# A change to a kernel

A Trainium2 kernel in raw Bass. Each change is traced through the code before it is run; then its result is given, and at the end why.

## The inputs

From the reference program:

~~~python
kernel_name = 'mk_seq_postln_d1_jaxref_r4_4be0c8'
_drawn_inputs = setup_inputs
def setup_inputs(seed: int=0):
    np.random.seed(seed)
    _w = jnp.asarray
    def _L0_attn_setup():
        import jax, jax.numpy as jnp
        import numpy as np
        D_MODEL = 256
        NHEAD = 16
        WIN = 128
        key = jax.random.key(seed)
        k0, k1, k2 = jax.random.split(key, 3)
        B, S = (4, 1024)
        x = jax.random.normal(k0, (B, S, D_MODEL), dtype=jnp.float32)
        Wqkv = jax.random.normal(k1, (D_MODEL, 3 * D_MODEL), dtype=jnp.float32) * 0.02
        bqkv = jnp.zeros((3 * D_MODEL,), dtype=jnp.float32)
        Wout = jax.random.normal(k2, (D_MODEL, D_MODEL), dtype=jnp.float32) * 0.02
        bout = jnp.zeros((D_MODEL,), dtype=jnp.float32)
        return {'x': x, 'Wqkv': Wqkv, 'bqkv': bqkv, 'Wout': Wout, 'bout': bout}
    _L0_attn_in = _L0_attn_setup()
    def _L0_ffn_setup():
        import jax, jax.numpy as jnp
        import numpy as np
        EPS = 1e-05
        def _quantize(W):
            gamma = jnp.mean(jnp.abs(W))
            return jnp.clip(jnp.round(W / (gamma + EPS)), -1.0, 1.0)
        key = jax.random.key(seed)
        k_x, k_w1, k_b1, k_w2, k_b2 = jax.random.split(key, 5)
        n_embd = 256
        d_ff = 4 * n_embd
        B, S = (4, 1024)
        bound1 = 1.0 / np.sqrt(n_embd)
        bound2 = 1.0 / np.sqrt(d_ff)
        x = jax.random.normal(k_x, (B, S, n_embd), dtype=jnp.float32)
        W1 = jax.random.uniform(k_w1, (d_ff, n_embd), jnp.float32, -bound1, bound1)
        b1 = jax.random.uniform(k_b1, (d_ff,), jnp.float32, -bound1, bound1)
        W2 = jax.random.uniform(k_w2, (n_embd, d_ff), jnp.float32, -bound2, bound2)
        b2 = jax.random.uniform(k_b2, (n_embd,), jnp.float32, -bound2, bound2)
        return {'x': x, 'W1': W1, 'b1': b1, 'W2': W2, 'b2': b2}
    _L0_ffn_in = _L0_ffn_setup()
    _d = {'L0_attn_x': _L0_attn_in['x'], 'L0_attn_Wqkv': _L0_attn_in['Wqkv'], 'L0_attn_bqkv': _L0_attn_in['bqkv'], 'L0_attn_Wout': _L0_attn_in['Wout'], 'L0_attn_bout': _L0_attn_in['bout'], 'L0_ffn_W1': _L0_ffn_in['W1'], 'L0_ffn_b1': _L0_ffn_in['b1'], 'L0_ffn_W2': _L0_ffn_in['W2'], 'L0_ffn_b2': _L0_ffn_in['b2']}
    _x0 = _d['L0_attn_x']
    _d['L0_attn_x'] = jax.random.normal(jax.random.fold_in(jax.random.key(seed), 1), (16, 512, 256), dtype=_x0.dtype)
    del _x0
    return _d
def setup_inputs(seed=0):
    import zlib
    import numpy as np
    out = dict(_drawn_inputs(seed))
    spreads = {'L0_attn_bqkv': (0.0, 0.1), 'L0_attn_bout': (0.0, 0.1)}
    factors = {'L0_attn_Wqkv': 8.0, 'L0_ffn_b1': 21.92, 'L0_ffn_b2': 64.0}
    for name, (base, spread) in spreads.items():
        noise = np.random.default_rng([zlib.crc32(name.encode()), seed]).standard_normal(out[name].shape)
        drawn = base * np.exp(spread * noise) if base else spread * noise
        out[name] = jnp.asarray(drawn.astype(out[name].dtype))
    for name, factor in factors.items():
        out[name] = (out[name] * factor).astype(out[name].dtype)
    return out
~~~

## The kernel

This version passes the check below. Parts that the changes do not touch are left out, as marked.

~~~python
from contextlib import ExitStack
import concourse.bass as bass
from concourse import mybir
F32 = mybir.dt.float32
F32R = mybir.dt.float32r
ALU = mybir.AluOpType
ACT = mybir.ActivationFunctionType
P = 128
B, S, D = 16, 512, 256
H, DH, W = 16, 16, 128
FF = 1024
NB = S // W
KC = D // P
FC = FF // P
QUADS = H // 4
TB = S // P
EPS = 1e-5
SCALE = 1.0 / 16.0
MASKED = -1e30
CONSTANTS = 8
PCOL = {1: (0, 384, 0, 384), 2: (768, 384, 128, 384), 3: (1536, 512, 256, 256), 0: (1792, 512, 0, 256)}
PW = 2560
SIDE = [
    [("qk", 0), "nmt", "pva", "pvb", "ut", ("vp", 0), ("ot", 0), ("ot", 1), ("qk", 1), ("qk", 2), ("op", 0),
     ("op", 1)],
    [("ln1", 0), ("ln1", 1), ("ln1", 2), ("vp", 1), "nmt", ("ln1", 3), "pva", "pvb", ("x1", 0), ("x1", 1),
     ("x1", 2), ("x1", 3), ("qk", 3), ("x1t", 0), ("x1t", 1), "ut", ("f1", 0, 0)],
    [("f1", 0, 1), ("xs", 0), ("f1", 0, 2), ("f1", 0, 3), ("xs", 1), "pva", "nmt", "pvb", ("f2", 0), "ut",
     ("f1", 1, 0)],
    [("f1", 1, 1), "nmt", "xr", ("ln2", 0), ("ln2", 1), ("f1", 1, 2), "pva", "pvb", ("f1", 1, 3), "ut", ("f2", 1),
     ("ln2", 2), ("ln2", 3)],
]
COST = {"qk": (3072, 6), "vp": (3072, 12), "op": (3072, 12), "ut": (1024, 4), "ot": (1024, 4), "x1t": (1024, 4),
        "nmt": (256, 1), "f1": (2560, 10), "f2": (8192, 32), "pva": (3200, 2), "pvb": (3200, 2)}
UNITS = 12
BLOCKS = ((1,), (2,), (3, 0))
N_MAX = 3
SCORES_AT = (0.72, 0.88)
MAXIMA_AT = (0.36, 0.88)
LAG = {"ln1": 1, "ln2": 1, "qk": 1, "ot": 1, "x1t": 0, "f1": 0, "op": 1, "ut": 0, "f2": 1}
N_SHARED = 6 - N_MAX
USES_BANK = {"pva", "ut", "qk", "ot", "op", "vp", "x1t", "f1", "f2", "nmt"}
POST = {"ot", "op", "ln1", "x1", "x1t", "f1", "f2", "ln2"}
def name_of(step):
    return step if isinstance(step, str) else step[0]
def banks():
    out, n = {}, 0
    for v in range(QUADS):
        for step in SIDE[v]:
            if name_of(step) in USES_BANK:
                out[(v, step)] = n % N_SHARED
                n += 1
        out[(v, "pvb")] = out[(v, "pva")]
    return out
NEEDS = {"ot": "ut", "op": "ot", "f1": "x1t", "f2": "f1"}
# ... lines 56 to 62 left out
        at, slot = 0, []
# ... lines 64 to 70 left out
BANK = banks()
WOVEN = weave()
def stages(at):
    if at is None:
        return True, True, True, True
    return 0 <= at < B, 1 <= at <= B, 0 <= at + 1 < B, 0 <= at + 2 < B
def row_of(v, step, at):
    attn, post, nxt, nxt2 = stages(at)
    name = name_of(step)
    if name in POST:
        return (-1, None) if post else None
    if name in ("qk", "vp"):
        return (1, None) if nxt else None
    if name == "xs":
        return (2, None) if nxt2 else None
    if name == "xr":
        return (0, None) if attn else None
    if name == "nmt":
        if v < 3:
            return (0, v + 1) if attn else None
        return (1, 0) if nxt else None
    if v == 0:
        return (-1, 3) if post else None
    return (0, v - 1) if attn else None
def max_quad(v, at):
    attn, _, nxt, _ = stages(at)
    if v < 2:
        return (0, v + 2) if attn else None
    return (1, v - 2) if nxt else None
def dve_order(v):
    out, late, maxima = [], [], 0
    def due(now):
        while late and late[0][0] <= now:
            out.append(("side", late.pop(0)[1]))
# ... lines 105 to 113 left out
        after = late[-1][0] + 1 if late and name_of(late[-1][1]) == name_of(step) in ("ln1", "ln2") else 0
# ... lines 115 to 118 left out
def steps(eng, step):
    for at in (-2, -1, 0, 1):
        step(at, at)
    with eng.Fori(2, B - 2) as b:
        step(b, None)
    for at in (B - 2, B - 1, B):
        step(at, at)
def in_register(eng, count):
    if isinstance(count, int):
        return count
    reg = eng.alloc_register()
    eng.reg_mov(reg, count)
    return eng.snap(reg)
def postln_layer(nc, xT, x, wqkv, bqk, bv, wout, bout, w1T, b1, w2T, b2, out):
    ctx = ExitStack()
    with ctx:
        def sb(name, shape, dt=F32):
            return ctx.enter_context(nc.sbuf_tensor(name, shape, dt))
        def sem(name):
            return ctx.enter_context(nc.semaphore(name))
        WQKV = [sb("wqkv_hi", [P, KC, 3 * D], F32R), sb("wqkv_lo", [P, KC, 3 * D], F32R)]
        WOUT = [sb("wout_hi", [P, KC, D], F32R), sb("wout_lo", [P, KC, D], F32R)]
        W1Q = sb("w1q", [P, KC, FF], F32R)
        W2Q = sb("w2q", [P, FC, D], F32R)
        B1 = sb("b1_rows", [2, FF], F32R)
        ONES2 = sb("ones_rows", [2, S // 2], F32R)
        BQK = sb("bqk", [P, 4])
        BV = sb("bv_cols", [P, KC])
        BOUT = sb("bout_rep", [P, D])
        B2 = sb("b2_rep", [P, D])
        IDN = sb("identity", [P, P])
        ONES = sb("ones", [P, P])
        BAND = sb("band", [P, 3 * W])
        XRAW = sb("x_raw", [P, KC, S])
        XT = [sb("xT_hi", [P, KC, S], F32R), sb("xT_lo", [P, KC, S], F32R)]
        QK = [[sb(f"qk{j}_hi", [P, S], F32R), sb(f"qk{j}_lo", [P, S], F32R)] for j in range(4)]
        SQ = sb("q_stack", [P, 8, S], F32R)
        SK = sb("k_stack", [P, 8, S], F32R)
        VN = sb("v_next", [P, TB, D])
        VAUG = sb("v_aug", [P, QUADS, TB, 4, 32])
        PR = sb("probs", [P, 2, 2, PW])
        U = sb("u", [P, S])
        RC = sb("recip", [P, TB * 4])
        ON = sb("o_norm", [P, TB, D])
        OT = [sb("oT_hi", [P, KC, S], F32R), sb("oT_lo", [P, KC, S], F32R)]
        Y = sb("y", [P, TB, D])
        X1 = sb("x1", [P, TB, D])
        X1T = [sb("x1T_hi", [P, KC, S], F32R), sb("x1T_lo", [P, KC, S], F32R)]
        HID = [sb("hid_hi", [P, FC, S // 2], F32R), sb("hid_lo", [P, FC, S // 2], F32R)]
        RMAX = sb("rmax", [P, 4, NB])
        NM = sb("neg_max", [P, 2, 4, NB])
        NMT = sb("neg_maxT", [8 * NB, 2, W], F32R)
        ST = sb("ln_stats", [P, TB, 6])
        MV1 = sb("ln1_mv", [P, TB, 2])
        MV2 = sb("ln2_mv", [P, TB, 2])
        VE = sb("var_eps", [P, TB])
        HALF = sb("minus_half", [P, TB])
        RS1 = sb("ln1_rstd", [P, TB])
        NEG1 = sb("ln1_neg_mean", [P, TB])
        NMR1 = sb("ln1_neg_mean_rstd", [P, TB])
        RS2 = sb("ln2_rstd", [P, TB])
        ABS = sb("abs_sums", [P, 3])
        THR = sb("thresholds", [P, 4])
        def bank(name):
            return ctx.enter_context(nc.psum_tensor(name, [P, 512], F32))
        PST = [bank("st_a"), bank("st_b")]
        PMX = [bank(f"mx{i}") for i in range(N_MAX)]
        PG = [bank(f"shared{n}") for n in range(N_SHARED)]
        FLAT = "p c n -> p (c n)"
        PRF = PR[:, 1].rearrange("p g w -> p (g w)")
        HALF_W = KC * FF // 2
        WQRAW = PRF[:, 0:KC * 3 * D].rearrange("p (c n) -> p c n", c=KC)
        WORAW = PRF[:, KC * 3 * D:KC * 4 * D].rearrange("p (c n) -> p c n", c=KC)
# ... lines 192 to 195 left out
        QTMP = X1T[0][:, :, :].rearrange(FLAT)
        QUANTISED = [(1, 0), (1, 1), (0, 1), (0, 0)]
        s_wq = sem("wqkv_in")
        s_w1 = sem("w1_in")
        s_w2 = sem("w2_in")
        s_small = sem("bqk_bv_in")
        s_const = sem("constants")
        s_blank = sem("blank_constants")
        s_dconst = sem("threshold_steps")
        s_wo = sem("wout_b1_in")
        s_b2 = sem("bout_b2_in")
        s_b1 = sem("b1_lo_in")
        s_abs = sem("abs_sums_done")
        s_gam = sem("abs_totals_full")
# ... lines 210 to 212 left out
        s_quant = sem("weights_quantised")
# ... lines 214 to 222 left out
        s_stk = [sem(f"stack_in{v}") for v in range(4)]
        s_mxf = sem("max_scores_full")
        s_mxr = sem("max_read")
# ... lines 226 to 228 left out
        s_nmt = sem("neg_maxT_done")
        s_nmin = [sem(f"neg_max_in{v}") for v in range(4)]
        s_stf = sem("scores_full")
# ... lines 232 to 243 left out
        s_opf = sem("out_proj_full")
# ... lines 245 to 255 left out
        s_f1f = sem("ffn1_full")
# ... lines 257 to 267 left out
        def _(sp):
            sp.dma_start(WQRAW, wqkv.rearrange("(c p) n -> p c n", p=P)).then_inc(s_wq, 16)
            sp.dma_start(BQK[:, :], bqk).then_inc(s_small, 16)
            sp.dma_start(BV[:, :], bv).then_inc(s_small, 16)
            def more_weights():
                for k in range(2):
                    sp.dma_start(W1RAW[k], w1T[P * k:P * k + P]).then_inc(s_w1, 16)
                w2_place = PRF[:, W2AT:W2AT + 2 * HALF_W].rearrange("p (c n) -> p c n", c=FC)
                sp.dma_start(w2_place, w2T.rearrange("(c p) n -> p c n", p=P)).then_inc(s_w2, 16)
                sp.dma_start(WORAW, wout.rearrange("(c p) n -> p c n", p=P)).then_inc(s_wo, 16)
                sp.dma_start(B1R, b1[None, :]).then_inc(s_wo, 16)
                sp.dma_start(BOUT[:, :], bout[None, :].to_broadcast([P, D])).then_inc(s_b2, 16)
                sp.dma_start(B2[:, :], b2[None, :].to_broadcast([P, D])).then_inc(s_b2, 16)
            def stack(r, v, first):
                c, ih = v // 2, v % 2
                sp.wait_ge(s_qkh, 4 * r + 2 * c + 2)
                sp.wait_ge(s_qkl, 4 * r + 2 * c + 2)
                if not first:
                    sp.wait_ge(s_stf, 12 * (4 * r - 4 + v) + 12)
                half = slice(64 * ih, 64 * ih + 64)
                heads = slice(4 * ih, 4 * ih + 4)
                for dst, j, terms in ((SQ, 2 * c, (0, 1, 0)), (SK, 2 * c + 1, (0, 0, 1))):
                    for t, part in enumerate(terms):
                        rows = slice(64 * c + 16 * t, 64 * c + 16 * t + 16)
                        sp.dma_start(dst[rows, heads, :].bitcast(F32), QK[j][part][half, :].bitcast(F32)).then_inc(s_stk[v], 16)
            def step(b, at):
                attn, post, nxt, nxt2 = stages(at)
                if nxt2:
                    if at != -2:
                        sp.wait_ge(s_xl, b + 2)
                    sp.dma_start(XRAW[:, :, :], xT[bass.ds(b + 2, 1)].rearrange("a (c p) t -> p (a c) t", p=P)) \
                        .then_inc(s_x, 16)
                if at == -2:
                    more_weights()
                    sp.wait_ge(s_const, CONSTANTS)
                if at == 0:
                    sp.wait_ge(s_wsplit_l, 3)
                    sp.dma_start(B1[1:2, :].bitcast(F32), Y[0:1, :, :].rearrange("p t d -> p (t d)")) \
                        .then_inc(s_b1, 16)
                for v in range(QUADS):
                    if v == 0 and attn:
                        stack(b, 3, at == 0)
# ... lines 310 to 313 left out
                    if v == 2 and attn:
                        if at == 0:
                            sp.wait_ge(s_b1, 16)
                        else:
                            sp.wait_ge(s_x1, 4 * b)
                        sp.dma_start(Y[:, :, :], x[bass.ds(b, 1)].rearrange("a (t p) d -> p (a t) d", p=P)) \
                            .then_inc(s_xr, 16)
                    q = row_of(v, "nmt", at)
                    if q is not None:
                        r, vq = b + q[0], q[1]
                        sp.wait_ge(s_nmt, 4 * r + vq + 1)
                        c, ih = vq // 2, vq % 2
                        rows = SQ[64 * c + 48:64 * c + 50, 4 * ih:4 * ih + 4, :].bitcast(F32)
                        sp.dma_start(rows.rearrange("a g (n q) -> a (g n) q", n=NB), NMT[:, vq % 2].bitcast(F32)).then_inc(s_nmin[vq], 16)
                if post:
                    store(b, 1)
            def store(b, hf):
                sp.wait_ge(s_o, 4 * (b - 1) + 2 * hf + 2)
                sp.dma_start(out[bass.ds(b - 1, 1), 256 * hf:256 * hf + 256].rearrange("a (t p) d -> p (a t) d", p=P),
                             X1[:, 2 * hf:2 * hf + 2, :]).then_inc(s_od, 16)
            steps(sp, step)
            sp.wait_ge(s_od, 32 * B)
        @block.tensor
        def _(pe):
            pe.wait_ge(s_const, CONSTANTS)
            pe.wait_ge(s_wsplit_h, 1)
            pe.wait_ge(s_wsplit_l, 1)
            def weight_totals():
                pe.wait_ge(s_abs, 3)
                pe.matmul(PMX[0][:, 0:2], ONES[:, :], ABS[:, 0:2], start=True, stop=False)
                pe.matmul(PMX[0][:, 0:1], ONES[:, :], ABS[:, 2:3], start=False, stop=True).then_inc(s_gam, 1)
                pe.wait_ge(s_thr, 1)
            reader = [None] * N_SHARED
            def bank_free(n, b):
                if reader[n] is not None:
                    s, per_row, count, dr = reader[n]
                    pe.wait_ge(s, per_row * (b + dr) + count)
                return PG[n]
            def scores(b, v, i, at):
                g, u = i // 3, i % 3
                c, hd = v // 2, 4 * (v % 2) + g
                rows = slice(64 * c, 64 * c + 50)
                if i == 0:
                    pe.wait_ge(s_stk[v], 96 * b + 96)
                    pe.wait_ge(s_nmin[v], 16 * b + 16)
                if not (at == 0 and v == 0 and i < 2):
                    pe.wait_ge(s_exp, 12 * (4 * b + v) + i - 1)
                for m in BLOCKS[u]:
                    _, _, q0, n = PCOL[m]
                    col = n * (m == 0)
                    mm = pe.matmul(PST[i % 2][:, col:col + n], SK[rows, hd, W * m:W * m + W],
                                   SQ[rows, hd, q0:q0 + n], start=True, stop=True)
                mm.then_inc(s_stf, 1)
            def max_scores(r, v, i, first):
                g, u = i // 3, i % 3
                c, hd = v // 2, 4 * (v % 2) + g
                rows = slice(64 * c, 64 * c + 48)
                if i == 0:
                    pe.wait_ge(s_stk[v], 96 * r + 96)
                if not (first and v == 0 and i < N_MAX):
                    pe.wait_ge(s_mxr, 12 * (4 * r + v) + i - N_MAX + 1)
                for m in BLOCKS[u]:
                    _, _, k0, n = PCOL[m]
                    col = n * (m == 0)
                    mm = pe.matmul(PMX[i % N_MAX][:, col:col + n], SQ[rows, hd, W * m:W * m + W],
                                   SK[rows, hd, k0:k0 + n], start=True, stop=True)
                mm.then_inc(s_mxf, 1)
            def split3(ps, lhs, rhs, passed):
                terms = [(a, z, kc) for kc in range(KC) for a, z in ((0, 0), (1, 0), (0, 1))]
                for n, (a, z, kc) in enumerate(terms):
                    passed()
                    mm = pe.matmul(ps, lhs(a, kc), rhs(z, kc), start=(n == 0), stop=(n == len(terms) - 1))
                return mm
            def side_work(v, step, b, dr, vq, at, passed):
# ... lines 388 to 391 left out
                if n is not None:
                    G = PG[n] if name == "pvb" else bank_free(n, b)
                if name == "pva" or name == "pvb":
                    q = 4 * r + vq
                    if name == "pva":
                        pe.wait_ge(s_mask, 2 * q + 2)
                        pe.wait_ge(s_va, q + 1)
                    for m in ((0, 1) if name == "pva" else (2, 3)):
                        passed()
                        col, pitch, q0, width = PCOL[m]
                        for g in range(4):
                            lo = col + pitch * (g % 2)
                            mm = pe.matmul(G[32 * g:32 * g + 32, q0:q0 + width], VAUG[:, vq, m, g, :],
                                           PR[:, vq % 2, g // 2, lo:lo + width], start=(m == 0), stop=(m == 3),
                                           skip_group_check=True)
                    if name == "pvb":
                        mm.then_inc(s_pvf, 1)
                        reader[n] = (s_u, 4, vq + 1, dr)
                elif name == "ut":
                    pe.wait_ge(s_u, 4 * r + vq + 1)
                    for t in range(TB):
                        passed()
                        mm = pe.transpose(G[:, P * t:P * t + P], U[:, P * t:P * t + P], IDN[:, :])
                    mm.then_inc(s_utf, 1)
                    reader[n] = (s_on, 4, vq + 1, dr)
                elif name == "nmt":
                    pe.wait_ge(s_nm, 4 * r + vq + 1)
                    pe.transpose(G[0:8 * NB, 0:W], NM[:, :, :, :].rearrange("p a g n -> p (a g n)"), IDN[:, :]) \
                        .then_inc(s_nmtf, 1)
                    reader[n] = (s_nmt, 4, vq + 1, dr)
                elif name == "qk":
                    j = step[1]
                    if j == 0:
                        pe.wait_ge(s_xh, 2 * r + 2)
# ... lines 426 to 430 left out
                elif name == "vp":
                    i = step[1]
                    for t in (2 * i, 2 * i + 1):
                        mm = split3(G[:, D * (t % 2):D * (t % 2) + D],
                                    lambda a, kc: XT[a][:, kc, P * t:P * t + P],
                                    lambda z, kc: WQKV[z][:, kc, 2 * D:3 * D], passed)
                    mm.then_inc(s_vf, 1)
                    reader[n] = (s_v, 2, i + 1, dr)
                elif name == "ot":
                    i = step[1]
                    pe.wait_ge(s_on, 4 * r + 4)
                    for t in range(TB):
                        passed()
                        mm = pe.transpose(G[:, P * t:P * t + P], ON[:, t, P * i:P * i + P], IDN[:, :])
                    mm.then_inc(s_otf, 1)
                    reader[n] = (s_otl, 2, i + 1, dr)
                elif name == "op":
# ... lines 448 to 453 left out
                    for t in (2 * i, 2 * i + 1):
                        mm = split3(G[:, D * (t % 2):D * (t % 2) + D],
                                    lambda a, kc: OT[a][:, kc, P * t:P * t + P],
                                    lambda z, kc: WOUT[z][:, kc, :], passed)
                    mm.then_inc(s_opf, 1)
                    reader[n] = (s_y, 2, i + 1, dr)
                elif name == "x1t":
                    i = step[1]
                    pe.wait_ge(s_x1, 4 * r + 4)
                    for t in range(TB):
                        passed()
                        mm = pe.transpose(G[:, P * t:P * t + P], X1[:, t, P * i:P * i + P], IDN[:, :])
                    mm.then_inc(s_x1tf, 1)
                    reader[n] = (s_x1l, 2, i + 1, dr)
                elif name == "f1":
# ... lines 469 to 471 left out
                    if first and hf == 0 and p == 0:
                        pe.wait_ge(s_quant, 4)
                        pe.wait_ge(s_wsplit_h, 3)
                        pe.wait_ge(s_b1, 16)
                    for k, f in enumerate((2 * p, 2 * p + 1)):
                        ps = G[:, 256 * k:256 * k + 256]
                        passed()
                        pe.matmul(ps, B1[:, P * f:P * f + P], ONES2[:, :], start=True, stop=False)
                        for kc in range(KC):
                            for a in range(2):
                                passed()
                                mm = pe.matmul(ps, W1Q[:, kc, P * f:P * f + P],
                                               X1T[a][:, kc, 256 * hf:256 * hf + 256],
                                               start=False, stop=(kc == KC - 1 and a == 1))
                    mm.then_inc(s_f1f, 1)
                    reader[n] = (s_hl, 8, 4 * hf + p + 1, dr)
                elif name == "f2":
# ... lines 489 to 491 left out
                    for t in range(2):
                        for f in range(FC):
                            for a in range(2):
                                passed()
                                mm = pe.matmul(G[:, D * t:D * t + D], HID[a][:, f, P * t:P * t + P],
                                               W2Q[:, f, :], start=(f == 0 and a == 0),
                                               stop=(f == FC - 1 and a == 1))
                    mm.then_inc(s_f2f, 1)
                    reader[n] = (s_z, 2, hf + 1, dr)
            def step(b, at):
# ... lines 502 to 509 left out
                        def units(until):
                            for place, kind, i in woven:
                                if places[0] <= place < until:
                                    if kind == "scores" and attn:
                                        scores(b, v, i, at)
                                    elif kind == "max" and q is not None:
                                        max_scores(b + q[0], q[1], i, at == -1)
                            places[0] = until
                        def passed():
                            units(places[0] + 1)
# ... lines 520 to 529 left out
        def _(act):
            act.wait_ge(s_wq, 16)
            act.activation(WQKV[0][:, :, :], WQRAW, ACT.Identity).then_inc(s_wsplit_h, 1)
            def weight_sums(i):
                if i == 0:
                    act.wait_ge(s_w1, 32)
                    for k in range(2):
                        act.activation(W1Q[:, k, :], W1RAW[k], ACT.Abs, accum_out=ABS[:, 2 * k:2 * k + 1]) \
                            .then_inc(s_abs, 1)
                else:
                    act.wait_ge(s_w2, 16)
                    raw = PRF[:, W2AT:W2AT + 2 * HALF_W]
                    act.activation(W2Q[:, :, :].rearrange(FLAT), raw, ACT.Abs, accum_out=ABS[:, 1:2]).then_inc(s_abs, 1)
            def other_weights():
                act.wait_ge(s_wo, 32)
                act.activation(WOUT[0][:, :, :], WORAW, ACT.Identity).then_inc(s_wsplit_h, 1)
                act.activation(B1[0:1, :], B1R, ACT.Identity).then_inc(s_wsplit_h, 1)
            def exp(b, v, i, at):
                q = 4 * b + v
                g, u = i // 3, i % 3
                if i == 0 and not (at == 0 and v < 2):
                    act.wait_ge(s_pvf, q - 1)
                if at == 0 and v == 1 and i == 0:
                    act.wait_ge(s_wsplit_l, 3)
                    act.wait_ge(s_quant, 2)
                first, n = ((0, 384), (768, 384), (1536, 512))[u]
                lo = first + n * (g % 2)
                act.wait_ge(s_stf, 12 * q + i + 1)
                act.activation(PR[:, v % 2, g // 2, lo:lo + n], PST[i % 2][:, 0:n], ACT.Exp, scale=SCALE) \
                    .then_inc(s_exp, 1)
            def side_work(v, step, b, dr, vq, at):
# ... lines 561 to 564 left out
                G = PG[n] if n is not None else None
                if name == "xs":
                    kc = step[1]
                    act.wait_ge(s_x, 16 * r + 16)
                    if not first:
                        act.wait_ge(s_qkf, 4 * r)
                        act.wait_ge(s_vf, 2 * r)
                    act.activation(XT[0][:, kc, :], XRAW[:, kc, :], ACT.Identity).then_inc(s_xh, 1)
                elif name == "qk":
                    j = step[1]
# ... lines 575 to 577 left out
                    if not first:
                        act.wait_ge(s_stk[2 * (j // 2)], 96 * r)
                        act.wait_ge(s_stk[2 * (j // 2) + 1], 96 * r)
                    act.activation(QK[j][0][:, :], G[:, :], ACT.Identity, bias=BQK[:, j:j + 1]) \
                        .then_inc(s_qkh, 1)
                elif name == "vp":
# ... lines 584 to 586 left out
                        act.wait_ge(s_va, 4 * r)
                    act.activation(VN[:, 2 * i:2 * i + 2, :].rearrange("p t d -> p (t d)"), G[:, :],
                                   ACT.Identity).then_inc(s_v, 1)
                elif name == "nmt":
                    q = 4 * r + vq
                    act.wait_ge(s_nmtf, q + 1)
                    if not (first and vq < 2):
                        act.wait_ge(s_nmin[(vq + 2) % 4], 16 * r + (0 if vq < 2 else 16))
                    act.activation(NMT[:, vq % 2], G[0:8 * NB, 0:W], ACT.Identity).then_inc(s_nmt, 1)
                elif name == "pvb":
                    q = 4 * r + vq
                    act.wait_ge(s_pvf, q + 1)
                    if not (first and vq == 0):
                        act.wait_ge(s_utf, q)
                    act.activation(U[:, :], G[:, :], ACT.Identity).then_inc(s_u, 1)
                elif name == "ot":
                    i = step[1]
                    act.wait_ge(s_otf, 2 * r + i + 1)
                    if not first:
                        act.wait_ge(s_opf, 2 * r)
                    act.activation(OT[0][:, i, :], G[:, :], ACT.Identity, bias=BV[:, i:i + 1]).then_inc(s_oth, 1)
                elif name == "x1" and step[1] % 2 == 0:
                    t = step[1]
                    act.wait_ge(s_nmr, 2 * r + 2)
                    if not first:
                        act.wait_ge(s_od, 32 * r)
                    act.activation(X1[:, t, :], Y[:, t, :], ACT.Identity, bias=NMR1[:, t:t + 1],
                                   scale=RS1[:, t:t + 1]).then_inc(s_x1, 1)
                elif name == "x1t":
                    i = step[1]
                    act.wait_ge(s_x1tf, 2 * r + i + 1)
                    if not first:
                        act.wait_ge(s_f1f, 8 * r)
                    act.activation(X1T[0][:, i, :], G[:, :], ACT.Identity).then_inc(s_x1h, 1)
                elif name == "f1":
                    hf, p = step[1], step[2]
                    act.wait_ge(s_f1f, 8 * r + 4 * hf + p + 1)
                    if not (first and hf == 0):
                        act.wait_ge(s_f2f, 2 * r + hf)
# ... lines 626 to 639 left out
                        row = row_of(v, step, at)
                        if row is not None:
                            side_work(v, step, b, *row, at)
            steps(act, step)
        @block.vector
        def _(dve):
            dve.memset(ONES[:, :], 1.0).then_inc(s_const, 1)
            dve.memset(VAUG[:, :, :, :, :], 1.0).then_inc(s_const, 1)
            dve.wait_ge(s_wsplit_h, 1)
            dve.tensor_tensor(WQKV[1][:, :, :], WQRAW, WQKV[0][:, :, :].bitcast(F32), ALU.subtract) \
                .then_inc(s_wsplit_l, 1)
            def other_weights():
                dve.wait_ge(s_wsplit_h, 3)
                dve.tensor_tensor(WOUT[1][:, :, :], WORAW, WOUT[0][:, :, :].bitcast(F32), ALU.subtract) \
                    .then_inc(s_wsplit_l, 1)
                dve.tensor_tensor(Y[0:1, :, :].rearrange("p t d -> p (t d)"), B1R, B1[0:1, :].bitcast(F32),
                                  ALU.subtract).then_inc(s_wsplit_l, 1)
            def thresholds():
                dve.wait_ge(s_gam, 1)
                dve.tensor_scalar(THR[:, 0:2], PMX[0][:, 0:2], 1.0 / (D * FF), EPS, ALU.mult, ALU.add) \
                    .then_inc(s_dconst, 1)
                dve.wait_ge(s_dconst, 1)
                dve.tensor_scalar(THR[:, 2:4], THR[:, 0:2], -0.5, None, ALU.mult).then_inc(s_dconst, 1)
                dve.wait_ge(s_dconst, 2)
                dve.tensor_scalar(THR[:, 0:2], THR[:, 0:2], 0.5, None, ALU.mult).then_inc(s_thr, 1)
            def quantise(n):
                i, k = QUANTISED[n]
                raw = (W1RAW, W2RAW)[i][k]
                ternary = (W1Q, W2Q)[i][:, :, :].rearrange(FLAT)[:, HALF_W * k:HALF_W * (k + 1)]
                dve.wait_ge(s_thr, 1)
                if n > 0:
                    dve.wait_ge(s_quant, n)
                dve.tensor_scalar(QTMP, raw, THR[:, 2 + i:3 + i], None, ALU.is_lt).then_inc(s_dconst, 1)
                dve.wait_ge(s_dconst, 3 + n)
                dve.scalar_tensor_tensor(ternary, raw, THR[:, i:i + 1], QTMP.bitcast(F32), ALU.is_gt,
                                         ALU.subtract).then_inc(s_quant, 1)
# ... lines 676 to 690 left out
            def neg_max(r, v, first):
                q = 4 * r + v
                dve.wait_ge(s_mxr, 12 * q + 12)
                if not (first and v == 0):
                    dve.wait_ge(s_nmtf, q)
                dve.tensor_scalar(NM[:, 0].bitcast(F32R), RMAX[:, :, :], -1.0, None, ALU.mult) \
                    .then_inc(s_nmh, 1)
                dve.wait_ge(s_nmh, q + 1)
                dve.scalar_tensor_tensor(NM[:, 1], RMAX[:, :, :], -1.0, NM[:, 0], ALU.mult,
                                         ALU.subtract).then_inc(s_nm, 1)
            def side_work(v, step, b, dr, vq, at):
# ... lines 702 to 705 left out
                G = PG[n] if n is not None else None
# ... lines 707 to 819 left out
        def _(pool):
            pool.memset(IDN[:, :], 0.0).then_inc(s_blank, 1)
            pool.memset(BAND[:, :], 0.0).then_inc(s_blank, 1)
            pool.wait_ge(s_blank, 2)
            pool.affine_select(out=IDN[:, :], in_=IDN[:, :], compare_op=ALU.not_equal, fill=1.0, base=0,
                               pattern=[[-1, P]], channel_multiplier=1).then_inc(s_const, 1)
            pool.affine_select(out=BAND[:, 0:W], in_=BAND[:, 0:W], compare_op=ALU.is_ge, fill=MASKED, base=0,
                               pattern=[[1, W]], channel_multiplier=-1).then_inc(s_const, 1)
            pool.affine_select(out=BAND[:, 2 * W:3 * W], in_=BAND[:, 2 * W:3 * W], compare_op=ALU.is_ge,
                               fill=MASKED, base=0, pattern=[[-1, W]], channel_multiplier=1) \
                .then_inc(s_const, 1)
            pool.memset(HALF[:, :], -0.5).then_inc(s_const, 1)
            pool.memset(ONES2[:, :].bitcast(F32), 1.0).then_inc(s_const, 1)
            pool.memset(SK[:, :, :].bitcast(F32), 1.0).then_inc(s_const, 1)
            pool.wait_ge(s_const, CONSTANTS)
            def mask(b, v, g):
                count = in_register(pool, 3 * (16 * b + 4 * v + g) + 3)
                pool.wait_ge(s_const, CONSTANTS)
                pool.wait_ge(s_exp, count)
                pr = PR[:, v % 2, g // 2, :]
                inner = pr[:, 0:1536].rearrange("p (m w) -> p m w", w=384)
                outer = pr[:, 1536:2560].rearrange("p (h w) -> p h w", w=512)
                for pr_before, n in ((inner[:, :, 0:W], 4), (outer[:, :, 0:W], 2)):
                    pool.affine_select(out=pr_before, in_=pr_before, compare_op=ALU.is_ge, fill=0.0, base=0,
                                       pattern=[[0, n], [1, W]], channel_multiplier=-1)
                for pr_after, n in ((inner[:, :, 2 * W:3 * W], 4), (outer[:, :, 3 * W:4 * W], 2)):
                    last = pool.affine_select(out=pr_after, in_=pr_after, compare_op=ALU.is_ge, fill=0.0, base=0,
                                              pattern=[[0, n], [-1, W]], channel_multiplier=1)
                last.then_inc(s_mask, 1)
            def v_in_place(r, v, first):
                count = in_register(pool, 4 * (r - 1) + v + 1)
                made = in_register(pool, 2 * r + 2)
                pool.wait_ge(s_const, CONSTANTS)
                pool.wait_ge(s_v, made)
                if not first:
                    pool.wait_ge(s_pvf, count)
                pool.tensor_copy(VAUG[:, v, :, :, 0:DH],
                                 VN[:, :, 64 * v:64 * v + 64].rearrange("p t (g d) -> p t g d", g=4)) \
                    .then_inc(s_va, 1)
            def side_work(v, step, b, dr, vq, at):
                name = name_of(step)
                r = b + dr
# ... lines 862 to 921 left out
def kernel(L0_attn_x, L0_attn_Wqkv, L0_attn_bqkv, L0_attn_Wout, L0_attn_bout, L0_ffn_W1, L0_ffn_b1,
# ... lines 923 to 944 left out
    aps = {n: nc.dram_tensor(f"in_{n}", a.shape, mybir.dt.from_np(a.dtype), kind="ExternalInput").ap()
           for n, a in arrays.items()}
    out = nc.dram_tensor("out", (B, S, D), F32, kind="ExternalOutput").ap()
# ... lines 948 to 951 left out
~~~

## The check

Each version is built for the chip and then run in the instruction-level simulator with its race detector on. The run must end, and the outputs must be finite and agree with the reference within bounds. A version can fail by a data race, a semaphore race, a deadlock, NaN or inf, wrong values, a read of memory that it has not written, or a refusal by the build. The simulator fills memory that was never written with NaN and refuses most reads of bytes that still belong to an earlier tile.

## Change 1, to the kernel above

~~~diff
--- before.py
+++ after.py
@@ -17,21 +17,19 @@
 EPS = 1e-5
 SCALE = 1.0 / 16.0
 MASKED = -1e30
-CONSTANTS = 8
+CONSTANTS = 10
 PCOL = {1: (0, 384, 0, 384), 2: (768, 384, 128, 384), 3: (1536, 512, 256, 256), 0: (1792, 512, 0, 256)}
 PW = 2560
 SIDE = [
-    [("qk", 0), "nmt", "pva", "pvb", "ut", ("vp", 0), ("ot", 0), ("ot", 1), ("qk", 1), ("qk", 2), ("op", 0),
-     ("op", 1)],
+    [("qk", 0), "nmt", "pva", "pvb", "ut", ("vp", 0), ("ot", 0), ("ot", 1), ("qk", 1), ("op", 0), ("op", 1)],
     [("ln1", 0), ("ln1", 1), ("ln1", 2), ("vp", 1), "nmt", ("ln1", 3), "pva", "pvb", ("x1", 0), ("x1", 1),
-     ("x1", 2), ("x1", 3), ("qk", 3), ("x1t", 0), ("x1t", 1), "ut", ("f1", 0, 0)],
-    [("f1", 0, 1), ("xs", 0), ("f1", 0, 2), ("f1", 0, 3), ("xs", 1), "pva", "nmt", "pvb", ("f2", 0), "ut",
-     ("f1", 1, 0)],
-    [("f1", 1, 1), "nmt", "xr", ("ln2", 0), ("ln2", 1), ("f1", 1, 2), "pva", "pvb", ("f1", 1, 3), "ut", ("f2", 1),
-     ("ln2", 2), ("ln2", 3)],
+     ("qk", 2), ("x1", 2), ("x1", 3), "ut", ("qk", 3), ("x1t", 0), ("x1t", 1), ("f1", 0, 0)],
+    [("f1", 0, 1), "nmt", ("f1", 0, 2), "pva", "pvb", ("f1", 0, 3), "ut", ("f2", 0), ("f1", 1, 0)],
+    [("f1", 1, 1), "nmt", ("xs", 0), "xr", ("ln2", 0), ("ln2", 1), ("f1", 1, 2), ("xs", 1), "pva", "pvb",
+     ("f1", 1, 3), "ut", ("f2", 1), ("ln2", 2), ("ln2", 3)],
 ]
 COST = {"qk": (3072, 6), "vp": (3072, 12), "op": (3072, 12), "ut": (1024, 4), "ot": (1024, 4), "x1t": (1024, 4),
-        "nmt": (256, 1), "f1": (2560, 10), "f2": (8192, 32), "pva": (3200, 2), "pvb": (3200, 2)}
+        "nmt": (256, 1), "f1": (2560, 10), "f2": (8192, 32), "pva": (1300, 1), "pvb": (1300, 1)}
 UNITS = 12
 BLOCKS = ((1,), (2,), (3, 0))
 N_MAX = 3
@@ -140,34 +138,35 @@
         WOUT = [sb("wout_hi", [P, KC, D], F32R), sb("wout_lo", [P, KC, D], F32R)]
         W1Q = sb("w1q", [P, KC, FF], F32R)
         W2Q = sb("w2q", [P, FC, D], F32R)
-        B1 = sb("b1_rows", [2, FF], F32R)
-        ONES2 = sb("ones_rows", [2, S // 2], F32R)
+        B1 = sb("b1_rows", [P, FF], F32R)
+        ONES2 = sb("ones_rows", [P, P], F32R)
         BQK = sb("bqk", [P, 4])
         BV = sb("bv_cols", [P, KC])
         BOUT = sb("bout_rep", [P, D])
         B2 = sb("b2_rep", [P, D])
         IDN = sb("identity", [P, P])
-        ONES = sb("ones", [P, P])
+        ONES = ONES2[:, :].bitcast(F32)
         BAND = sb("band", [P, 3 * W])
         XRAW = sb("x_raw", [P, KC, S])
         XT = [sb("xT_hi", [P, KC, S], F32R), sb("xT_lo", [P, KC, S], F32R)]
         QK = [[sb(f"qk{j}_hi", [P, S], F32R), sb(f"qk{j}_lo", [P, S], F32R)] for j in range(4)]
         SQ = sb("q_stack", [P, 8, S], F32R)
-        SK = sb("k_stack", [P, 8, S], F32R)
+        SK = [sb("k_stack_top", [P, 8, S], F32R), sb("k_stack_bottom", [P, 8, S], F32R)]
         VN = sb("v_next", [P, TB, D])
         VAUG = sb("v_aug", [P, QUADS, TB, 4, 32])
         PR = sb("probs", [P, 2, 2, PW])
         U = sb("u", [P, S])
         RC = sb("recip", [P, TB * 4])
         ON = sb("o_norm", [P, TB, D])
-        OT = [sb("oT_hi", [P, KC, S], F32R), sb("oT_lo", [P, KC, S], F32R)]
+        OT = [sb("oT_x1T_hi", [P, KC, S], F32R), sb("oT_x1T_lo", [P, KC, S], F32R)]
+        X1T = OT
         Y = sb("y", [P, TB, D])
         X1 = sb("x1", [P, TB, D])
-        X1T = [sb("x1T_hi", [P, KC, S], F32R), sb("x1T_lo", [P, KC, S], F32R)]
         HID = [sb("hid_hi", [P, FC, S // 2], F32R), sb("hid_lo", [P, FC, S // 2], F32R)]
         RMAX = sb("rmax", [P, 4, NB])
-        NM = sb("neg_max", [P, 2, 4, NB])
-        NMT = sb("neg_maxT", [8 * NB, 2, W], F32R)
+        NMW = sb("neg_max", [P, 72])
+        NM = NMW[:, 0:8 * NB].rearrange("p (a g n) -> p a g n", a=2, g=4)
+        NMT = sb("neg_maxT", [8 * NB, W], F32R)
         ST = sb("ln_stats", [P, TB, 6])
         MV1 = sb("ln1_mv", [P, TB, 2])
         MV2 = sb("ln2_mv", [P, TB, 2])
@@ -177,8 +176,8 @@
         NEG1 = sb("ln1_neg_mean", [P, TB])
         NMR1 = sb("ln1_neg_mean_rstd", [P, TB])
         RS2 = sb("ln2_rstd", [P, TB])
-        ABS = sb("abs_sums", [P, 3])
-        THR = sb("thresholds", [P, 4])
+        SUMS = sb("abs_sums_thresholds", [P, 8])
+        ABS, THR = SUMS[:, 0:3], SUMS[:, 4:8]
         def bank(name):
             return ctx.enter_context(nc.psum_tensor(name, [P, 512], F32))
         PST = [bank("st_a"), bank("st_b")]
@@ -199,6 +198,7 @@
         s_w1 = sem("w1_in")
         s_w2 = sem("w2_in")
         s_small = sem("bqk_bv_in")
+        s_ones = sem("ones_in_k_stack")
         s_const = sem("constants")
         s_blank = sem("blank_constants")
         s_dconst = sem("threshold_steps")
@@ -282,11 +282,15 @@
                 c, ih = v // 2, v % 2
                 sp.wait_ge(s_qkh, 4 * r + 2 * c + 2)
                 sp.wait_ge(s_qkl, 4 * r + 2 * c + 2)
+                if first and v == 0:
+                    sp.wait_ge(s_ones, 32)
                 if not first:
                     sp.wait_ge(s_stf, 12 * (4 * r - 4 + v) + 12)
+                if not (first and v < 2):
+                    sp.wait_ge(s_mxf, 12 * (4 * r + v - 2) + 12)
                 half = slice(64 * ih, 64 * ih + 64)
                 heads = slice(4 * ih, 4 * ih + 4)
-                for dst, j, terms in ((SQ, 2 * c, (0, 1, 0)), (SK, 2 * c + 1, (0, 0, 1))):
+                for dst, j, terms in ((SQ, 2 * c, (0, 1, 0)), (SK[c], 2 * c + 1, (0, 0, 1))):
                     for t, part in enumerate(terms):
                         rows = slice(64 * c + 16 * t, 64 * c + 16 * t + 16)
                         sp.dma_start(dst[rows, heads, :].bitcast(F32), QK[j][part][half, :].bitcast(F32)).then_inc(s_stk[v], 16)
@@ -300,6 +304,9 @@
                 if at == -2:
                     more_weights()
                     sp.wait_ge(s_const, CONSTANTS)
+                    for c in range(2):
+                        sp.dma_start(SK[c][124 + 2 * c:126 + 2 * c, :, :].bitcast(F32), SQ[0:2, :, :].bitcast(F32)) \
+                            .then_inc(s_ones, 16)
                 if at == 0:
                     sp.wait_ge(s_wsplit_l, 3)
                     sp.dma_start(B1[1:2, :].bitcast(F32), Y[0:1, :, :].rearrange("p t d -> p (t d)")) \
@@ -322,9 +329,11 @@
                     if q is not None:
                         r, vq = b + q[0], q[1]
                         sp.wait_ge(s_nmt, 4 * r + vq + 1)
+                        if at is None or 4 * (at + q[0]) + vq > 1:
+                            sp.wait_ge(s_stf, 12 * (4 * r + vq - 1))
                         c, ih = vq // 2, vq % 2
-                        rows = SQ[64 * c + 48:64 * c + 50, 4 * ih:4 * ih + 4, :].bitcast(F32)
-                        sp.dma_start(rows.rearrange("a g (n q) -> a (g n) q", n=NB), NMT[:, vq % 2].bitcast(F32)).then_inc(s_nmin[vq], 16)
+                        rows = SQ[124 + 2 * c:126 + 2 * c, 4 * ih:4 * ih + 4, :].bitcast(F32)
+                        sp.dma_start(rows.rearrange("a g (n q) -> a (g n) q", n=NB), NMT[:, :].bitcast(F32)).then_inc(s_nmin[vq], 16)
                 if post:
                     store(b, 1)
             def store(b, hf):
@@ -340,8 +349,8 @@
             pe.wait_ge(s_wsplit_l, 1)
             def weight_totals():
                 pe.wait_ge(s_abs, 3)
-                pe.matmul(PMX[0][:, 0:2], ONES[:, :], ABS[:, 0:2], start=True, stop=False)
-                pe.matmul(PMX[0][:, 0:1], ONES[:, :], ABS[:, 2:3], start=False, stop=True).then_inc(s_gam, 1)
+                pe.matmul(PMX[0][:, 0:2], ONES, ABS[:, 0:2], start=True, stop=False)
+                pe.matmul(PMX[0][:, 0:1], ONES, ABS[:, 2:3], start=False, stop=True).then_inc(s_gam, 1)
                 pe.wait_ge(s_thr, 1)
             reader = [None] * N_SHARED
             def bank_free(n, b):
@@ -352,22 +361,23 @@
             def scores(b, v, i, at):
                 g, u = i // 3, i % 3
                 c, hd = v // 2, 4 * (v % 2) + g
-                rows = slice(64 * c, 64 * c + 50)
                 if i == 0:
                     pe.wait_ge(s_stk[v], 96 * b + 96)
                     pe.wait_ge(s_nmin[v], 16 * b + 16)
+                    if v < 2 or stages(at)[2]:
+                        pe.wait_ge(s_stk[(v + 2) % 4], 96 * (b + v // 2) + 96)
                 if not (at == 0 and v == 0 and i < 2):
                     pe.wait_ge(s_exp, 12 * (4 * b + v) + i - 1)
                 for m in BLOCKS[u]:
                     _, _, q0, n = PCOL[m]
                     col = n * (m == 0)
-                    mm = pe.matmul(PST[i % 2][:, col:col + n], SK[rows, hd, W * m:W * m + W],
-                                   SQ[rows, hd, q0:q0 + n], start=True, stop=True)
+                    mm = pe.matmul(PST[i % 2][:, col:col + n], SK[c][:, hd, W * m:W * m + W],
+                                   SQ[:, hd, q0:q0 + n], start=True, stop=True)
                 mm.then_inc(s_stf, 1)
             def max_scores(r, v, i, first):
                 g, u = i // 3, i % 3
                 c, hd = v // 2, 4 * (v % 2) + g
-                rows = slice(64 * c, 64 * c + 48)
+                rows = slice(0, 112)
                 if i == 0:
                     pe.wait_ge(s_stk[v], 96 * r + 96)
                 if not (first and v == 0 and i < N_MAX):
@@ -376,7 +386,7 @@
                     _, _, k0, n = PCOL[m]
                     col = n * (m == 0)
                     mm = pe.matmul(PMX[i % N_MAX][:, col:col + n], SQ[rows, hd, W * m:W * m + W],
-                                   SK[rows, hd, k0:k0 + n], start=True, stop=True)
+                                   SK[c][rows, hd, k0:k0 + n], start=True, stop=True)
                 mm.then_inc(s_mxf, 1)
             def split3(ps, lhs, rhs, passed):
                 terms = [(a, z, kc) for kc in range(KC) for a, z in ((0, 0), (1, 0), (0, 1))]
@@ -397,7 +407,6 @@
                         pe.wait_ge(s_mask, 2 * q + 2)
                         pe.wait_ge(s_va, q + 1)
                     for m in ((0, 1) if name == "pva" else (2, 3)):
-                        passed()
                         col, pitch, q0, width = PCOL[m]
                         for g in range(4):
                             lo = col + pitch * (g % 2)
@@ -416,7 +425,7 @@
                     reader[n] = (s_on, 4, vq + 1, dr)
                 elif name == "nmt":
                     pe.wait_ge(s_nm, 4 * r + vq + 1)
-                    pe.transpose(G[0:8 * NB, 0:W], NM[:, :, :, :].rearrange("p a g n -> p (a g n)"), IDN[:, :]) \
+                    pe.transpose(G[0:72, 0:W], NMW[:, :], IDN[:, :]) \
                         .then_inc(s_nmtf, 1)
                     reader[n] = (s_nmt, 4, vq + 1, dr)
                 elif name == "qk":
@@ -476,7 +485,8 @@
                     for k, f in enumerate((2 * p, 2 * p + 1)):
                         ps = G[:, 256 * k:256 * k + 256]
                         passed()
-                        pe.matmul(ps, B1[:, P * f:P * f + P], ONES2[:, :], start=True, stop=False)
+                        pe.matmul(ps.rearrange("p (a t) -> p a t", a=2), B1[:, P * f:P * f + P],
+                                  ONES2[:, None, :].to_broadcast([P, 2, P]), start=True, stop=False)
                         for kc in range(KC):
                             for a in range(2):
                                 passed()
@@ -542,6 +552,7 @@
                     act.activation(W2Q[:, :, :].rearrange(FLAT), raw, ACT.Abs, accum_out=ABS[:, 1:2]).then_inc(s_abs, 1)
             def other_weights():
                 act.wait_ge(s_wo, 32)
+                act.wait_ge(s_const, CONSTANTS)
                 act.activation(WOUT[0][:, :, :], WORAW, ACT.Identity).then_inc(s_wsplit_h, 1)
                 act.activation(B1[0:1, :], B1R, ACT.Identity).then_inc(s_wsplit_h, 1)
             def exp(b, v, i, at):
@@ -590,9 +601,9 @@
                 elif name == "nmt":
                     q = 4 * r + vq
                     act.wait_ge(s_nmtf, q + 1)
-                    if not (first and vq < 2):
-                        act.wait_ge(s_nmin[(vq + 2) % 4], 16 * r + (0 if vq < 2 else 16))
-                    act.activation(NMT[:, vq % 2], G[0:8 * NB, 0:W], ACT.Identity).then_inc(s_nmt, 1)
+                    if not (first and vq == 0):
+                        act.wait_ge(s_nmin[(vq + 3) % 4], 16 * r + (0 if vq == 0 else 16))
+                    act.activation(NMT[:, :], G[0:8 * NB, 0:W], ACT.Identity).then_inc(s_nmt, 1)
                 elif name == "pvb":
                     q = 4 * r + vq
                     act.wait_ge(s_pvf, q + 1)
@@ -602,8 +613,10 @@
                 elif name == "ot":
                     i = step[1]
                     act.wait_ge(s_otf, 2 * r + i + 1)
-                    if not first:
-                        act.wait_ge(s_opf, 2 * r)
+                    if first:
+                        act.wait_ge(s_quant, 4)
+                    else:
+                        act.wait_ge(s_f1f, 8 * r)
                     act.activation(OT[0][:, i, :], G[:, :], ACT.Identity, bias=BV[:, i:i + 1]).then_inc(s_oth, 1)
                 elif name == "x1" and step[1] % 2 == 0:
                     t = step[1]
@@ -615,8 +628,7 @@
                 elif name == "x1t":
                     i = step[1]
                     act.wait_ge(s_x1tf, 2 * r + i + 1)
-                    if not first:
-                        act.wait_ge(s_f1f, 8 * r)
+                    act.wait_ge(s_opf, 2 * r + 2)
                     act.activation(X1T[0][:, i, :], G[:, :], ACT.Identity).then_inc(s_x1h, 1)
                 elif name == "f1":
                     hf, p = step[1], step[2]
@@ -643,8 +655,9 @@
             steps(act, step)
         @block.vector
         def _(dve):
-            dve.memset(ONES[:, :], 1.0).then_inc(s_const, 1)
             dve.memset(VAUG[:, :, :, :, :], 1.0).then_inc(s_const, 1)
+            dve.memset(NMW[:, :], 0.0).then_inc(s_const, 1)
+            dve.memset(SQ[:, :, :].bitcast(F32), 1.0).then_inc(s_const, 1)
             dve.wait_ge(s_wsplit_h, 1)
             dve.tensor_tensor(WQKV[1][:, :, :], WQRAW, WQKV[0][:, :, :].bitcast(F32), ALU.subtract) \
                 .then_inc(s_wsplit_l, 1)
@@ -830,7 +843,9 @@
                 .then_inc(s_const, 1)
             pool.memset(HALF[:, :], -0.5).then_inc(s_const, 1)
             pool.memset(ONES2[:, :].bitcast(F32), 1.0).then_inc(s_const, 1)
-            pool.memset(SK[:, :, :].bitcast(F32), 1.0).then_inc(s_const, 1)
+            pool.memset(B1[:, :].bitcast(F32), 0.0).then_inc(s_const, 1)
+            for half in SK:
+                pool.memset(half[:, :, :].bitcast(F32), 0.0).then_inc(s_const, 1)
             pool.wait_ge(s_const, CONSTANTS)
             def mask(b, v, g):
                 count = in_register(pool, 3 * (16 * b + 4 * v + g) + 3)
~~~

### Trace

1. Inventory, in diff order.
 - `CONSTANTS` goes 8 to 10; SIDE is reordered and COST for pva/pvb drops to one unit.
 - B1 and ONES2 grow to P partitions; ONES becomes a view of ONES2.
 - SK becomes two buffers, and X1T aliases OT.
 - NM becomes a view of a 72-column NMW, NMT is single-buffered, and ABS and THR share SUMS.
 - New semaphore `s_ones`. `stack` gains waits on `s_ones` and `s_mxf`. SP adds two DMAs from SQ into SK. The nmt DMA moves to rows 124 to 127 behind an `s_stf` wait.
 - PE: scores contract 128 rows, maxima 112, the nmt transpose is 72 wide, and the f1 bias moving operand is broadcast.
 - ACT: waits change in other_weights, nmt, ot and x1t.
 - DVE and Pool: the set of constant memsets changes.

2. Does the SBUF allocation still fit? Per-partition bytes:
 - Weights: 12288 + 4096 + 8192 + 8192.
 - B1 4096, ONES2 512, BQK and BV 24, BOUT and B2 2048, IDN 512, BAND 1536: running total 41496.
 - XRAW 4096, XT 8192, QK 16384, SQ 16384, SK 32768: 119320.
 - VN 4096, VAUG 8192, PR 40960, U 2048, RC 64, ON 4096, OT 8192, Y 4096, X1 4096, HID 16384: 211544.
 - The small tiles (RMAX 64, NMW 288, NMT 512, ST 96, MV 64, six of 16, SUMS 32) add 1152: 212696.
 The Trainium skill's SBUF page gives about 208 KiB usable, 212992 bytes. Rounding the eight tiles below 32 bytes up to 32 adds 136, giving 212832. It fits narrowly.

3. Are the new operands legal? `SQ[124 + 2 * c:126 + 2 * c, ...]` is touched by DMA only, with the partition in dim 0. Matmul operands start at partition 0 with 112 or 128 rows. The transpose writes `G[0:72, 0:W]` from NMW `[P, 72]`. The bias matmul's output and moving operand are both `[P, 2, P]`. Nothing printed makes any of these illegal.

4. Are the 128 contracted rows defined? SK[c] is zeroed by Pool, then receives 48 data rows at 64c and ones at 124+2c. SQ is memset to 1.0, so unused SQ rows are defined, and they multiply the zeros of SK[c]. B1 is zeroed before `B1[0:1]` and `B1[1:2]` are filled, so ONES2 over 128 rows adds only hi and lo. The values come out right if those memsets complete first, which rests on `s_const`.

5. Count `s_const`. The passing code:
 - DVE: ONES, VAUG = 2.
 - Pool: IDN, BAND left, BAND right, HALF, ONES2, SK = 6.
 - Sum 8, equal to its `CONSTANTS = 8`, so no hidden increment is needed.
 After the change:
 - DVE: VAUG, NMW, SQ = 3.
 - Pool: IDN, BAND left, BAND right = 3, HALF = 4, ONES2 = 5, B1 = 6.
 - Then `for half in SK: pool.memset(half[:, :, :]...).then_inc(s_const, 1)` runs twice: 7 and 8.
 - Sum 11, against `CONSTANTS = 10`.

6. What does a wait for 10 of 11 mean? DVE makes 3 and Pool 8, on two engines that nothing orders. The value 10 can be reached by 2 DVE + 8 Pool or by 3 DVE + 7 Pool. So the missing one is either the SQ memset (DVE's last) or the SK[1] memset (Pool's last). The first `wait_ge(s_const, CONSTANTS)` on each of SP, PE and Pool can be met by different increments, and the eleventh increment is ordered with none of them. The printed waits on `s_const` stand on SP, PE, ACT and Pool. Does a later wait restore order? No printed wait asks for 11.

7. Data consequence. At `at == -2` SP passes the wait and issues `dma_start(SK[c][124 + 2 * c:126 + 2 * c], SQ[0:2])`.
 - With SK[1] missing, the c = 1 DMA writes rows 126 and 127 while Pool's memset may still be zeroing them; a late zero would erase the ones.
 - With SQ missing, both DMAs read SQ rows that DVE may still be writing.
 Pool has two 4096-element memsets at its end, so SK[1] is plausibly the late one. `s_ones` only reports the DMAs and does not cover the memset. Pool's own wait after the loop is no help, since it too asks for 10.

8. Remaining places: the OT/X1T alias. QTMP lies in it; ACT's first `ot` waits `s_quant` 4, later ones wait `s_f1f` 8r, and x1t waits `s_opf` 2r+2 before overwriting. The DVE halves are left out, so they are not judged.

9. SQ hazards.
 - `stack(r, v)` waits for maxima of quad 4r+v-2, which now read the other half's rows. For r=0, v=2 that is `s_mxf` 12, max(0,0), issued at `at == -1`.
 - Scores of v=2 at b wait for stack (b+1, 0), which needs scores (b, 0) and maxima (b, 2), both earlier: no cycle in the printed lines.
 - The nmt DMA for (b+1, 0) waits `s_stf` 12(4b+3), the end of scores (b, 2), the last earlier reader of heads 0 to 3. This closes.

10. NMT single buffer: ACT for vq=1 of row r waits `s_nmin[0]` at 16r+16, and vq=0 waits `s_nmin[3]` at 16r. Each is the DMA of the preceding quad, so the overwrite is ordered. The schedule in `weave` is left out.

11. Weighing. The count of 11 against 10 is certain on every schedule and is met in the prologue by the first waits on `s_const`, before any matmul. It shows as a wait that different increments can meet, with the data race on SK[1] or SQ as its consequence. The forecast is a semaphore race; a data race report over the same memset is the next likely form.

Verdict before the run: it fails with a semaphore race (chance of passing: 4 in 100).

### Result

The version failed with a semaphore race.

~~~text
SemaphoreRace: SP (I-64) waits for semaphore $105 constants >= 10, which can be met by DVE (I-5057) (incremented it to 1), DVE (I-5058) (incremented it to 2), DVE (I-5059) (incremented it to 3), Pool (I-7072) (incremented it to 4), Pool (I-7075) (incremented it to 5), Pool (I-7078) (incremented it to 6), Pool (I-7081) (incremented it to 7), Pool (I-7082) (incremented it to 8), Pool (I-7083) (incremented it to 9), Pool (I-7084) (incremented it to 10) and also by DVE (I-5057) (incremented it to 1), DVE (I-5058) (incremented it to 2), Pool (I-7072) (incremented it to 4), Pool (I-7075) (incremented it to 5), Pool (I-7078) (incremented it to 6), Pool (I-7081) (incremented it to 7), Pool (I-7082) (incremented it to 8), Pool (I-7083) (incremented it to 9), Pool (I-7084) (incremented it to 10), Pool (I-7085) (incremented it to 11): on hardware the wait may pass after either.
~~~

## Trying a fix

Steps 5 and 6 found it: 3 DVE and 8 Pool increments make 11, while SP (I-64) waits on `constants` for 10. The message's second set leaves out DVE (I-5059), the SQ memset, and takes in Pool (I-7085), the SK[1] memset. `CONSTANTS` must be 11, which mends every wait.

~~~diff
--- before.py
+++ after.py
@@ -18,5 +18,5 @@
 SCALE = 1.0 / 16.0
 MASKED = -1e30
-CONSTANTS = 10
+CONSTANTS = 11
 PCOL = {1: (0, 384, 0, 384), 2: (768, 384, 128, 384), 3: (1536, 512, 256, 256), 0: (1792, 512, 0, 256)}
 PW = 2560
~~~

With 11 the wait can pass only after all 3 DVE and 8 Pool increments, so the SQ and SK memsets precede the ones DMAs and every matmul. No increment stands behind such a wait, so no deadlock comes from the count. SBUF use is unchanged. The remaining risk is a second fault that this prologue stop hid: the OT/X1T alias on DVE, or SP's order of stacks in left-out lines. The printed waits close both, so a pass is likely. Chance of passing: 82 in 100.

The patched version passed the check.

The run confirms that waits for 11 pass and that this schedule shows no second fault in the simulator; the patched version was not run on a chip. The patch cures the fault and leaves the rest of the change in place. The forecast's "The printed waits close both" is false: the DVE halves and part of SP's stack order are in left-out lines, so that was a guess, which the pass bears out for the simulator.

## Why change 1 failed

The rule, from the message, is that a wait must not be satisfiable by different sets of increments. Before the change 2 + 6 = 8 increments met `CONSTANTS = 8`, so each wait needed them all; after it 3 + 8 = 11 stand against waits for 10.

A chip can be harmed (not run): after the short wait SP copies `SQ[0:2]` into `SK[c]`, which can read unfinished `SQ` or be zeroed by a late `SK[1]` memset. The Trainium skill's architecture page says that engines synchronize only through semaphores.

The trace in hindsight. The trace's forecast was right. Steps 5 and 6 decided it and hold. The recounts of space in step 2 (212696 bytes, 212832 after rounding), of `s_mxf` 12 for r=0, v=2 and of `s_stf` 12(4b+3) in step 9 hold too.

Step 7's data hazard follows from the same count. The message reports only the semaphore race, and the patched version waits for all the increments, so it lacks that hazard. The result settles steps 2 and 3 as far as the build: a program existed to run. Steps 8 and 10 rested partly on left-out lines (the DVE halves, `weave`); the patched version keeps those accesses and passes the simulator.

To carry over. When a change adds, splits or removes initialisers that count on one semaphore, expand the loops and compare the total over all engines with the wait value, leaving out increments that are ordered after the wait or after the increments that it counts. If engines that nothing orders make more increments than the wait asks for, different subsets can meet it and an initialiser may be unfinished.
